# First full version: single-core cross-attention plus top-2 MoE FFN in raw Bass, with a software-pipelined attention phase and hand-written semaphores across all engines

A Trainium2 kernel in raw Bass, reviewed for correctness before it was run.

## The reference

~~~python
import numpy as np
import jax
import jax.numpy as jnp
def _softmax(x, axis=-1):
    return jax.nn.softmax(x, axis=axis)
def _gelu(x):
    return jax.nn.gelu(x, approximate=True)
def _silu(x):
    return jax.nn.silu(x)
def _sigmoid(x):
    return jax.nn.sigmoid(x)
def _layernorm(x, axis=-1, eps=1e-05):
    m = jnp.mean(x, axis=axis, keepdims=True)
    v = jnp.var(x, axis=axis, keepdims=True)
    return (x - m) / jnp.sqrt(v + eps)
def _scatter_add(tgt, idx, src, axis=0):
    return tgt.at[idx].add(src)
def _segment_sum(src, seg, n):
    return jax.ops.segment_sum(src, seg, n)
kernel_name = 'mk_xattn_ffn_d1_seqx_r8_feebc7'
def setup_inputs(seed: int=0):
    np.random.seed(seed)
    _w = jnp.asarray
    def _rec_inputs():
        import jax
        import jax.numpy as jnp
        _rk = jax.random.key(seed)
        x = 7.22e-05 + 1 * jax.random.normal(jax.random.fold_in(_rk, 1), (64, 128, 128), jnp.float32)
        _lenS = 128 - jax.random.randint(jax.random.fold_in(_rk, 7), (64,), 0, max(1, 128 // 4) + 1, jnp.int32)
        _lenS2 = 77 - jax.random.randint(jax.random.fold_in(_rk, 8), (64,), 0, max(1, 77 // 4) + 1, jnp.int32)
        _ctx_768P = jax.random.normal(jax.random.fold_in(_rk, 11), (64, 16, 96), jnp.float32)
        _ctx_768c = jax.random.dirichlet(jax.random.fold_in(_rk, 511), 0.3 * jnp.ones((16,), jnp.float32), (64, 77))
        _ctx_768t = jnp.einsum('bsk,bkd->bsd', _ctx_768c, _ctx_768P)
        _ctx_768t = _ctx_768t * jax.lax.rsqrt(jnp.mean(jnp.square(_ctx_768t)) + 1e-12) * 0.953939
        ctx_768 = -7.36909e-05 + 0.999899 * (_ctx_768t + 0.3 * jax.random.normal(jax.random.fold_in(_rk, 611), (64, 77, 96), jnp.float32))
        return (x, ctx_768)
    x, ctx_768 = _rec_inputs()
    def _L0_xattn_setup():
        import jax, jax.numpy as jnp
        import numpy as np
        NUM_HEADS = 16
        HEAD_DIM = 64
        INNER = NUM_HEADS * HEAD_DIM
        QUERY_DIM = 128
        CONTEXT_DIM = 96
        SCALE = HEAD_DIM ** (-0.5)
        key = jax.random.key(seed)
        ks = jax.random.split(key, 6)
        B, NQ, NKV = (8, 128, 256)
        query = jax.random.normal(ks[0], (B, NQ, QUERY_DIM), dtype=jnp.float32)
        context = jax.random.normal(ks[1], (B, NKV, CONTEXT_DIM), dtype=jnp.float32)
        w_q = jax.random.normal(ks[2], (QUERY_DIM, INNER), dtype=jnp.float32) * QUERY_DIM ** (-0.5)
        w_kv = jax.random.normal(ks[3], (CONTEXT_DIM, 2 * INNER), dtype=jnp.float32) * CONTEXT_DIM ** (-0.5)
        w_out = jax.random.normal(ks[4], (INNER, QUERY_DIM), dtype=jnp.float32) * INNER ** (-0.5)
        b_out = jax.random.normal(ks[5], (QUERY_DIM,), dtype=jnp.float32) * 0.01
        return {'query': query, 'context': context, 'w_q': w_q, 'w_kv': w_kv, 'w_out': w_out, 'b_out': b_out}
    _L0_xattn_all = _L0_xattn_setup()
    _L0_xattn_in = {k: v for k, v in _L0_xattn_all.items() if k in ('w_q', 'w_kv', 'w_out', 'b_out')}
    del _L0_xattn_all
    def _L0_ffn_setup():
        import jax, jax.numpy as jnp
        import numpy as np
        H = 128
        I = 176
        E = 8
        TOPK = 2
        ROUTING_SCALE = 1.0
        W_STD = 0.02
        key = jax.random.key(seed)
        ks = jax.random.split(key, 8)
        x = jax.random.normal(ks[0], (2, 128, H), dtype=jnp.float32)
        router_w = jax.random.normal(ks[1], (E, H), dtype=jnp.float32) * W_STD
        w1 = jax.random.normal(ks[2], (E, I, H), dtype=jnp.float32) * W_STD
        w2 = jax.random.normal(ks[3], (E, H, I), dtype=jnp.float32) * W_STD
        w3 = jax.random.normal(ks[4], (E, I, H), dtype=jnp.float32) * W_STD
        sw1 = jax.random.normal(ks[5], (I, H), dtype=jnp.float32) * W_STD
        sw2 = jax.random.normal(ks[6], (H, I), dtype=jnp.float32) * W_STD
        sw3 = jax.random.normal(ks[7], (I, H), dtype=jnp.float32) * W_STD
        return {'x': x, 'router_w': router_w, 'w1': w1, 'w2': w2, 'w3': w3, 'sw1': sw1, 'sw2': sw2, 'sw3': sw3}
    _L0_ffn_all = _L0_ffn_setup()
    _L0_ffn_in = {k: v for k, v in _L0_ffn_all.items() if k in ('router_w', 'w1', 'w2', 'w3', 'sw1', 'sw2', 'sw3')}
    del _L0_ffn_all
    return {'x': x, 'ctx_768': ctx_768, 'L0_xattn_w_q': _L0_xattn_in['w_q'], 'L0_xattn_w_kv': _L0_xattn_in['w_kv'], 'L0_xattn_w_out': _L0_xattn_in['w_out'], 'L0_xattn_b_out': _L0_xattn_in['b_out'], 'L0_ffn_router_w': _L0_ffn_in['router_w'], 'L0_ffn_w1': _L0_ffn_in['w1'], 'L0_ffn_w2': _L0_ffn_in['w2'], 'L0_ffn_w3': _L0_ffn_in['w3'], 'L0_ffn_sw1': _L0_ffn_in['sw1'], 'L0_ffn_sw2': _L0_ffn_in['sw2'], 'L0_ffn_sw3': _L0_ffn_in['sw3']}
def reference(x, ctx_768, L0_xattn_w_q, L0_xattn_w_kv, L0_xattn_w_out, L0_xattn_b_out, L0_ffn_router_w, L0_ffn_w1, L0_ffn_w2, L0_ffn_w3, L0_ffn_sw1, L0_ffn_sw2, L0_ffn_sw3):
    import jax
    import jax.numpy as jnp
    def _L0_xattn_ref(query, context, w_q, w_kv, w_out, b_out):
        import jax, jax.numpy as jnp
        import numpy as np
        NUM_HEADS = 16
        HEAD_DIM = 64
        INNER = NUM_HEADS * HEAD_DIM
        QUERY_DIM = 128
        CONTEXT_DIM = 96
        SCALE = HEAD_DIM ** (-0.5)
        B, NQ, _ = query.shape
        NKV = context.shape[1]
        q = query @ w_q
        kv = context @ w_kv
        k, v = jnp.split(kv, 2, axis=-1)
        q = q.reshape(B, NQ, NUM_HEADS, HEAD_DIM).transpose(0, 2, 1, 3)
        k = k.reshape(B, NKV, NUM_HEADS, HEAD_DIM).transpose(0, 2, 1, 3)
        v = v.reshape(B, NKV, NUM_HEADS, HEAD_DIM).transpose(0, 2, 1, 3)
        scores = jnp.einsum('bhqd,bhkd->bhqk', q, k) * SCALE
        attn = jax.nn.softmax(scores, axis=-1)
        out = jnp.einsum('bhqk,bhkd->bhqd', attn, v)
        out = out.transpose(0, 2, 1, 3).reshape(B, NQ, INNER)
        return out @ w_out + b_out
    def _L0_ffn_ref(x, router_w, w1, w2, w3, sw1, sw2, sw3):
        import jax, jax.numpy as jnp
        import numpy as np
        H = 128
        I = 176
        E = 8
        TOPK = 2
        ROUTING_SCALE = 1.0
        W_STD = 0.02
        B, S, _ = x.shape
        x2 = x.reshape(-1, H)
        T = x2.shape[0]
        logits = x2 @ router_w.T
        scores = jax.nn.softmax(logits, axis=-1)
        _, idx = jax.lax.top_k(scores, TOPK)
        rw = jax.lax.stop_gradient(jnp.take_along_axis(logits, idx, axis=-1))
        rw = rw * ROUTING_SCALE
        gate = jnp.zeros((T, E), dtype=x2.dtype)
        gate = gate.at[jnp.arange(T)[:, None], idx].add(rw)
        moe_out = jnp.zeros_like(x2)
        for e in range(E):
            h = jax.nn.silu(x2 @ w1[e].T) * (x2 @ w3[e].T)
            y = h @ w2[e].T
            moe_out = moe_out + gate[:, e:e + 1] * y
        sh = jax.nn.silu(x2 @ sw1.T) * (x2 @ sw3.T)
        moe_out = moe_out + sh @ sw2.T
        return moe_out.reshape(B, S, H)
    x = x + _L0_xattn_ref(_layernorm(x, axis=-1), ctx_768, L0_xattn_w_q, L0_xattn_w_kv, L0_xattn_w_out, L0_xattn_b_out)
    x = x + _L0_ffn_ref(_layernorm(x, axis=-1), L0_ffn_router_w, L0_ffn_w1, L0_ffn_w2, L0_ffn_w3, L0_ffn_sw1, L0_ffn_sw2, L0_ffn_sw3)
    return x
_drawn_inputs = setup_inputs
def setup_inputs(seed=0):
    import zlib
    import numpy as np
    out = dict(_drawn_inputs(seed))
    spreads = {}
    factors = {'L0_xattn_b_out': 5.546,
     'L0_ffn_router_w': 8.0,
     'L0_ffn_w1': 8.0,
     'L0_ffn_w2': 8.0,
     'L0_ffn_w3': 8.0,
     'L0_ffn_sw1': 8.0,
     'L0_ffn_sw2': 8.0,
     'L0_ffn_sw3': 8.0}
    for name, (base, spread) in spreads.items():
        noise = np.random.default_rng([zlib.crc32(name.encode()), seed]).standard_normal(out[name].shape)
        drawn = base * np.exp(spread * noise) if base else spread * noise
        out[name] = jnp.asarray(drawn.astype(out[name].dtype))
    for name, factor in factors.items():
        out[name] = (out[name] * factor).astype(out[name].dtype)
    return out
~~~

## The kernel

A first version; none has passed the check yet.

The kernel keeps all of x resident in SBUF. It folds the q and k projections into one matrix per head, then runs a skewed pipeline over 64 batches in which scores, softmax, P·V, output projection and the next layernorm overlap. Precision is held by hi/lo splits in float32r and fp16, with V rescaled by powers of two. A second phase runs the router, an exact top-2 gate and the experts, with the shared expert packed into the same 13 chunks of 128. Every ordering is a counted semaphore, with a static prologue and epilogue around a dynamic loop.

~~~python
import numpy as np
import concourse.bass as bass
from concourse import mybir
from contextlib import ExitStack
NB, NQ, D = 64, 128, 128
NK, DC = 77, 96
H, DH = 16, 64
E, I, TOPK = 8, 176, 2
GB = 4
NG = NB // GB
HK = H * NK
KR = 96
FU = (E + 1) * I
FC = -(-FU // 128)
FP = FC * 128
SP = [(0, 6), (6, 12), (12, 16)]
OP = [(0, 6), (6, 11), (11, 16)]
GR = 16
EPS = 1e-5
VBOOST = 128.0
TINY = 2.0 ** -60
BIG = 3.0e38
def program(nc, x_d, ctx_d, ctxflat_d, wq_d, wk_d, wv_d, wo_d, bo_d, rw_d, w1_d, w3_d, w2_d, sel_d,
            ident_d, rank_d, out_d):
    F, R, HF, BF, U = (mybir.dt.float32, mybir.dt.float32r, mybir.dt.float16, mybir.dt.bfloat16,
                       mybir.dt.uint32)
    ACT, ALU, AX = mybir.ActivationFunctionType, mybir.AluOpType, mybir.AxisListType
    ds = bass.ds
    stack = ExitStack()
    with stack:
        def sb(name, shape, dt=F):
            return stack.enter_context(nc.sbuf_tensor(name, shape, dt))
        def bank(name):
            return stack.enter_context(nc.psum_tensor(name, [128, 512], F))
        def sem(name):
            return stack.enter_context(nc.semaphore(name))
        X = sb("X", [128, NB, D])
        ctx_raw = sb("ctx_raw", [DC, NB * NK])
        a_hi = sb("a_hi", [128, H * D], R)
        a_lo = sb("a_lo", [128, H * D], R)
        wv_hi = sb("wv_hi", [DC, H * DH], R)
        wv_lo = sb("wv_lo", [DC, H * DH], R)
        wo = sb("wo", [128, 8, D])
        G = sb("G", [128, 2 * GB, H, NK])
        cg_hi = sb("cg_hi", [DC, GB * NK], R)
        cg_lo = sb("cg_lo", [DC, GB * NK], R)
        cv_hi = sb("cv_hi", [DC, 2, NK], R)
        cv_lo = sb("cv_lo", [DC, 2, NK], R)
        xln = sb("xln", [128, 2, D])
        xT = sb("xT", [128, 2, NQ])
        P = sb("P", [128, 2, HK])
        pt_hi = sb("pt_hi", [128, 2, H * NQ], HF)
        pt_lo = sb("pt_lo", [128, 2, H * NQ], HF)
        v_hi = sb("v_hi", [KR, 2, H, DH + 1], HF)
        v_lo = sb("v_lo", [KR, 2, H, DH + 1], HF)
        O = sb("O", [128, 2, H * DH])
        OT = sb("OT", [128, 2, 8, NQ])
        xb = sb("xb", [128, 2, D])
        bo = sb("bo", [128, D])
        top = sb("top", [128, 2, H])
        rec = sb("rec", [128, 2, H])
        bn = sb("bn", [128, 6])
        mv = sb("mv", [128, 2, 2])
        ve = sb("ve", [128, 4])
        rstd = sb("rstd", [128, 2])
        half = sb("half", [128, 4])
        ident = sb("ident", [128, 128])
        w1_hi = sb("w1_hi", [128, FP], R)
        w1_lo = sb("w1_lo", [128, FP], R)
        w3_hi = sb("w3_hi", [128, FP], R)
        w3_lo = sb("w3_lo", [128, FP], R)
        rw = sb("rw", [128, E])
        rw_hi = sb("rw_hi", [128, E], R)
        rw_lo = sb("rw_lo", [128, E], R)
        sel = sb("sel", [128, FP], BF)
        amax = sb("amax", [128, 2])
        amall = sb("amall", [128, 2])
        sc = sb("sc", [128, 8])
        rank = sb("rank", [128, GB, E])
        wq_raw = O[0:DH, :, :].rearrange("p a n -> p (a n)")
        wk_raw = OT[0:DH, :, :, :].rearrange("p a c n -> p (a c n)")
        P_flat = P[:, :, :].rearrange("p a n -> p (a n)")
        wv_raw, wo_raw = P_flat[0:DC, 0:H * DH], P_flat[:, H * DH:2 * H * DH]
        w1_raw = pt_hi[:, :, :].rearrange("p a n -> p (a n)").bitcast(F)
        w3_raw = pt_lo[:, :, :].rearrange("p a n -> p (a n)").bitcast(F)
        G_flat = G[:, :, :, :].rearrange("p b h k -> p (b h k)")
        NF = NB * NK * DC // 128
        flat = G_flat[:, GB * HK:GB * HK + NF]
        w2 = P_flat[:, 0:FP].rearrange("p (c n) -> p c n", c=FC)
        NT = GB * NQ
        hid = G_flat[:, 0:FC * NT].rearrange("p (c n) -> p c n", c=FC)
        silu = G_flat[:, FC * NT:FC * NT + 2 * NT].rearrange("p (c n) -> p c n", c=2)
        gated = G_flat[:, (FC + 2) * NT:(FC + 4) * NT].rearrange("p (c n) -> p c n", c=2)
        x2T_hi, x2T_lo = a_hi, a_lo
        y2 = O[:, :, :].rearrange("p a n -> p (a n)")
        x2 = y2[:, 0:NT].rearrange("p (b n) -> p b n", b=GB)
        lgT = y2[0:E, NT:2 * NT]
        small = y2[:, 2 * NT:4 * NT]
        gate_rows = OT[:, 0, :, :].rearrange("p c n -> p (c n)")[:, 0:GB * 128]\
            .rearrange("p (b n) -> p b n", b=GB)
        gT = sb("gT", [128, 2 * NT], BF)
        SB = [bank(f"S{p}") for p in range(3)]
        QB = [bank(f"Q{p}") for p in range(2)]
        WB = [bank(f"W{p}") for p in range(3)]
        names = ("ld_x0 ld_x1 ld_x2 ld_ctx ld_flat ld_qk ld_wv ld_wo ld_w1 ld_w3 ld_rw ld_id ld_sel ld_w2 ld_bo "
                 "ld_rank st_out amax_done amax_all scale_step wv_lo_done wo_done a_mm a_hi_done a_lo_done wv_hi_done "
                 "w1_hi_done w3_hi_done rw_hi_done w_lo_done half_set ones_set pt_zero "
                 "s_S s_V s_G s_O s_PT s_T s_out s_xT "
                 "a_G a_Vhi a_exp a_PThi a_T a_xT a_cg a_cv "
                 "d_max d_sub d_Vlo d_rec d_On d_PTlo d_res d_bn d_aggr d_xln d_cg d_cv p_ve p_rstd p_xb "
                 "b_x2T b_lgT b_lg b_gT b_a b_b b_g b_y "
                 "c_x2hi c_lgT c_gT c_silu v_x2lo v_bn v_aggr v_x2 v_gate v_step v_gated v_hid v_out q_rstd q_ve gt_zero").split()
        s = {n: sem(n) for n in names}
        FIRST, LOOP0, LOOP1, LAST = -4, 4, NB - GB, NB
        def on(t, lo, hi):
            return not isinstance(t, int) or lo <= t < hi
        def at_slot(t, *which):
            return isinstance(t, int) and t in which
        def wait(eng, name, value):
            if not isinstance(value, int) or value > 0:
                eng.wait_ge(s[name], value)
        def apart(eng):
            eng.wait_ge(s["ld_id"], 16)
        def slots(eng, slot):
            for t in range(FIRST, LOOP0):
                slot(t, t % GB)
            with eng.Fori(1, LOOP1 // GB) as g:
                for j in range(GB):
                    slot(g * GB + j, j)
            for t in range(LOOP1, LAST + 1):
                slot(t, t % GB)
        block = stack.enter_context(nc.Block())
        @block.sync
        def _(sp):
            sp.dma_start(wk_raw[:, 0:H * DC], wk_d).then_inc(s["ld_qk"], 16)
            sp.dma_start(wq_raw, wq_d).then_inc(s["ld_qk"], 16)
            sp.dma_start(ctx_raw[:, 0:GB * NK], ctx_d[:, 0:GB * NK]).then_inc(s["ld_ctx"], 16)
            sp.dma_start(ident[:, :], ident_d).then_inc(s["ld_id"], 16)
            sp.dma_start(X[:, 0:GB, :], x_d[:, 0:GB, :]).then_inc(s["ld_x0"], 16)
            sp.dma_start(flat, ctxflat_d).then_inc(s["ld_flat"], 16)
            sp.dma_start(wv_raw, wv_d).then_inc(s["ld_wv"], 16)
            sp.dma_start(wo_raw, wo_d).then_inc(s["ld_wo"], 16)
            sp.dma_start(bo[:, :], bo_d).then_inc(s["ld_bo"], 16)
            sp.dma_start(ctx_raw[:, GB * NK:], ctx_d[:, GB * NK:]).then_inc(s["ld_ctx"], 16)
            sp.dma_start(w1_raw[:, 0:FP], w1_d).then_inc(s["ld_w1"], 16)
            sp.dma_start(w3_raw[:, 0:FP], w3_d).then_inc(s["ld_w3"], 16)
            sp.dma_start(rw[:, :], rw_d).then_inc(s["ld_rw"], 16)
            sp.dma_start(rank[:, :, :], rank_d).then_inc(s["ld_rank"], 16)
            sp.dma_start(X[:, GB:2 * GB, :], x_d[:, GB:2 * GB, :]).then_inc(s["ld_x1"], 16)
            sp.dma_start(X[:, 2 * GB:, :], x_d[:, 2 * GB:, :]).then_inc(s["ld_x2"], 16)
            sp.wait_ge(s["s_PT"], 4 * NB)
            sp.dma_start(w2, w2_d).then_inc(s["ld_w2"], 16)
            with sp.Fori(0, NG) as g:
                sp.wait_ge(s["v_out"], g + 1)
                sp.dma_start(out_d[:, ds(g * GB, GB), :], X[:, ds(g * GB, GB), :]).then_inc(s["st_out"], 16)
            sp.wait_ge(s["st_out"], 16 * NG)
        @block.gpsimd
        def _(pool):
            pool.dma_start(sel[:, :], sel_d).then_inc(s["ld_sel"], 16)
            pool.memset(half[:, :], -0.5).then_inc(s["half_set"], 1)
            for c in range(2):
                pool.wait_ge(s["amax_done"], c + 1)
                nc.gpsimd.partition_all_reduce(amall[:, c:c + 1], amax[:, c:c + 1], 128,
                                               bass.bass_isa.ReduceOp.max).then_inc(s["amax_all"], 1)
            pool.wait_ge(s["ld_bo"], 16)
            pool.wait_ge(s["half_set"], 1)
            def slot(t, j):
                if on(t, -2, NB - 2):
                    wait(pool, "d_aggr", t + 3)
                    apart(pool)
                    pool.tensor_scalar(ve[:, 0:1], mv[:, j % 2, 1:2], EPS, 1.0, ALU.add, ALU.mult).then_inc(s["p_ve"], 1)
                    pool.wait_ge(s["p_ve"], t + 3)
                    pool.tensor_tensor(rstd[:, j % 2:j % 2 + 1], ve[:, 0:1], half[:, 0:1], ALU.pow).then_inc(s["p_rstd"], 1)
                if on(t, 0, NB):
                    if isinstance(t, int):
                        pool.wait_ge(s[("ld_x0", "ld_x1", "ld_x2")[min(t // GB, 2)]], 16)
                    wait(pool, "d_res", t - 1)
                    pool.tensor_tensor(xb[:, j % 2:j % 2 + 1, :], X[:, ds(t, 1), :], bo[:, :].rearrange("p (a n) -> p a n", a=1),
                                       ALU.add).then_inc(s["p_xb"], 1)
            slots(pool, slot)
            with pool.Fori(0, NG) as g:
                pool.wait_ge(s["v_aggr"], g + 1)
                apart(pool)
                pool.tensor_scalar(ve[:, 0:4], small[:, 1:2 * GB:2], EPS, 1.0, ALU.add, ALU.mult).then_inc(s["q_ve"], 1)
                pool.wait_ge(s["q_ve"], g + 1)
                pool.tensor_tensor(small[:, 8:8 + GB], ve[:, 0:4], half[:, :], ALU.pow).then_inc(s["q_rstd"], 1)
        @block.scalar
        def _(act):
            for q in range(4):
                act.wait_ge(s["a_mm"], q + 1)
                act.activation(a_hi[0:DC, q * 512:(q + 1) * 512], [*SB, QB[0]][q][0:DC, :], ACT.Copy,
                               scale=DH ** -0.5).then_inc(s["a_hi_done"], 1)
            def slot(t, j):
                if on(t, FIRST, NB - GB) and j == 0:
                    if isinstance(t, int):
                        act.wait_ge(s["ld_ctx"], 16 if t == FIRST else 32)
                    wait(act, "s_G", 4 * (t + 4))
                    apart(act)
                    act.activation(cg_hi[:, :], ctx_raw[:, ds((t + 4) * NK, GB * NK)], ACT.Copy).then_inc(s["a_cg"], 1)
                if on(t, -1, NB - 1):
                    wait(act, "s_V", 2 * t)
                    apart(act)
                    act.activation(cv_hi[:, (j + 1) % 2, :], ctx_raw[:, ds((t + 1) * NK, NK)], ACT.Copy).then_inc(s["a_cv"], 1)
                def v_high(k):
                    wait(act, "s_V", 2 * t + k + 1)
                    if k == 0:
                        wait(act, "s_O", 3 * (t - 1))
                    act.activation(v_hi[0:NK, j % 2, 8 * k:8 * k + 8, 0:DH],
                                   WB[k][0:NK, :].rearrange("p (h n) -> p h n", h=8), ACT.Copy).then_inc(s["a_Vhi"], 1)
                def exps(p):
                    lo, hi = SP[p]
                    wait(act, "d_sub", 3 * t + p + 1)
                    act.activation(P[:, j % 2, lo * NK:hi * NK], P[:, j % 2, lo * NK:hi * NK], ACT.Exp).then_inc(s["a_exp"], 1)
                def g_out(k):
                    wait(act, "s_G", 4 * (t + 4) + k + 1)
                    if k == 0 and j == 0:
                        wait(act, "s_S", 3 * t)
                    half_ = (t // GB + 1) % 2 if isinstance(t, int) else ((t + 4) // GB) % 2
                    apart(act)
                    act.activation(G[:, ds(half_ * GB, GB), 4 * j + k, :],
                                   WB[(2, 0, 1, 2)[k]][:, 0:GB * NK].rearrange("p (b n) -> p b n", b=GB),
                                   ACT.Copy).then_inc(s["a_G"], 1)
                def pt_high(c):
                    wait(act, "s_PT", 4 * t + c + 1)
                    if c == 0:
                        wait(act, "s_O", 3 * (t - 1))
                        if at_slot(t, 0, 1):
                            act.wait_ge(s["pt_zero"], 1)
                    act.activation(pt_hi[0:NK, j % 2, c * 512:(c + 1) * 512], QB[(5 * j + c) % 2][0:NK, :],
                                   ACT.Copy).then_inc(s["a_PThi"], 1)
                def oT(k):
                    wait(act, "s_T", 2 * (t - 1) + k + 1)
                    wait(act, "s_out", t - 2)
                    act.activation(OT[:, (j + 1) % 2, 4 * k:4 * k + 4, :],
                                   WB[k][:, :].rearrange("p (c n) -> p c n", c=4), ACT.Copy).then_inc(s["a_T"], 1)
                now, gon, old = on(t, 0, NB), on(t, FIRST, NB - GB), on(t, 1, NB + 1)
                if now:
                    v_high(0); exps(0); v_high(1); exps(1)
                if gon:
                    g_out(0)
                if now:
                    exps(2)
                if gon:
                    g_out(1)
                if now:
                    pt_high(0)
                if gon:
                    g_out(2)
                if now:
                    pt_high(1)
                if gon:
                    g_out(3)
                if old:
                    oT(0); oT(1)
                if now:
                    pt_high(2); pt_high(3)
                if on(t, -1, NB - 1):
                    wait(act, "s_xT", t + 2)
                    wait(act, "s_S", 3 * t)
                    act.activation(xT[:, (j + 1) % 2, :], QB[(5 * j + 4) % 2][:, 0:NQ], ACT.Copy).then_inc(s["a_xT"], 1)
                if at_slot(t, FIRST):
                    act.wait_ge(s["scale_step"], 6)
                    act.wait_ge(s["ld_wv"], 16)
                    act.activation(wv_hi[:, :], wv_raw, ACT.Copy, scale=sc[0:DC, 4:5]).then_inc(s["wv_hi_done"], 1)
                    act.wait_ge(s["ld_wo"], 16)
                    act.activation(wo[:, :, :], wo_raw.rearrange("p (c n) -> p c n", c=8), ACT.Copy,
                                   scale=sc[:, 5:6]).then_inc(s["wo_done"], 1)
                    for w, (hi, raw) in {"w1": (w1_hi, w1_raw), "w3": (w3_hi, w3_raw)}.items():
                        act.wait_ge(s["ld_" + w], 16)
                        act.activation(hi[:, :], raw[:, 0:FP], ACT.Copy).then_inc(s[w + "_hi_done"], 1)
                    act.wait_ge(s["ld_rw"], 16)
                    act.activation(rw_hi[:, :], rw[:, :], ACT.Copy).then_inc(s["rw_hi_done"], 1)
            slots(act, slot)
            def x2_high(g):
                act.wait_ge(s["b_x2T"], g + 1)
                wait(act, "b_b", FC * (g - 1))
                apart(act)
                act.activation(x2T_hi[:, ds(g % 2 * NT, NT)], QB[1][:, :], ACT.Copy).then_inc(s["c_x2hi"], 1)
            def logits_out(g):
                act.wait_ge(s["b_lgT"], g + 1)
                act.activation(lgT, QB[1][0:E, :], ACT.Copy).then_inc(s["c_lgT"], 1)
            def gates_out(g):
                act.wait_ge(s["b_gT"], g + 1)
                apart(act)
                act.activation(gT[:, ds(g % 2 * NT, NT)], QB[1][:, :], ACT.Copy).then_inc(s["c_gT"], 1)
            def chunk(g, c):
                act.wait_ge(s["b_a"], FC * g + c + 1)
                wait(act, "v_gated", FC * g + max(c - 1, 0))
                act.activation(silu[:, c % 2, :], SB[c % 2][:, :], ACT.Silu).then_inc(s["c_silu"], 1)
            def group(g, more):
                for c in range(FC):
                    chunk(g, c)
                    if more and c == 3:
                        x2_high(g + 1)
                    if more and c == 5:
                        logits_out(g + 1)
                    if more and c == 11:
                        gates_out(g + 1)
            act.wait_ge(s["s_S"], 3 * NB)
            x2_high(0)
            logits_out(0)
            gates_out(0)
            group(0, True)
            with act.Fori(1, NG - 1) as g:
                group(g, True)
            group(NG - 1, False)
        @block.vector
        def _(dve):
            dve.wait_ge(s["ld_flat"], 16)
            dve.tensor_reduce(amax[:, 0:1], flat, AX.X, ALU.max, apply_absolute_value=True).then_inc(s["amax_done"], 1)
            dve.memset(amax[:, 1:2], 0.0).then_inc(s["scale_step"], 1)
            dve.wait_ge(s["scale_step"], 1)
            dve.wait_ge(s["ld_wv"], 16)
            dve.tensor_reduce(amax[0:DC, 1:2], wv_raw, AX.X, ALU.max, apply_absolute_value=True).then_inc(s["amax_done"], 1)
            for q in range(4):
                dve.wait_ge(s["a_hi_done"], q + 1)
                dve.scalar_tensor_tensor(a_lo[0:DC, q * 512:(q + 1) * 512], [*SB, QB[0]][q][0:DC, :], DH ** -0.5,
                                         a_hi[0:DC, q * 512:(q + 1) * 512].bitcast(F), ALU.mult,
                                         ALU.subtract).then_inc(s["a_lo_done"], 1)
            dve.wait_ge(s["amax_all"], 2)
            dve.tensor_scalar(sc[:, 0:2], amall[:, :], TINY, None, ALU.max).then_inc(s["scale_step"], 1)
            dve.wait_ge(s["scale_step"], 2)
            dve.tensor_scalar(sc[:, 2:4].bitcast(U), sc[:, 0:2].bitcast(U), 0x7F800000, None,
                              ALU.bitwise_and).then_inc(s["scale_step"], 1)
            dve.wait_ge(s["scale_step"], 3)
            dve.tensor_scalar(sc[:, 5:6], sc[:, 2:3], sc[:, 3:4], 1.0 / VBOOST, ALU.mult, ALU.mult).then_inc(s["scale_step"], 1)
            dve.reciprocal(sc[:, 6:8], sc[:, 2:4]).then_inc(s["scale_step"], 1)
            dve.wait_ge(s["scale_step"], 5)
            dve.tensor_scalar(sc[:, 4:5], sc[:, 6:7], sc[:, 7:8], VBOOST, ALU.mult, ALU.mult).then_inc(s["scale_step"], 1)
            dve.memset(v_lo[:, :, :, :], 0.0).then_inc(s["ones_set"], 1)
            dve.memset(v_hi[:, :, :, :], 1.0).then_inc(s["ones_set"], 1)
            def slot(t, j):
                if on(t, FIRST, NB - GB) and j == 0:
                    wait(dve, "a_cg", t // GB + 2 if isinstance(t, int) else (t + 8) // GB)
                    dve.tensor_tensor(cg_lo[:, :], ctx_raw[:, ds((t + 4) * NK, GB * NK)], cg_hi[:, :].bitcast(F),
                                      ALU.subtract).then_inc(s["d_cg"], 1)
                if on(t, -1, NB - 1):
                    wait(dve, "a_cv", t + 2)
                    dve.tensor_tensor(cv_lo[:, (j + 1) % 2, :], ctx_raw[:, ds((t + 1) * NK, NK)],
                                      cv_hi[:, (j + 1) % 2, :].bitcast(F), ALU.subtract).then_inc(s["d_cv"], 1)
                    wait(dve, "p_rstd", t + 2)
                    wait(dve, "s_xT", t)
                    k = (j + 1) % 2
                    dve.tensor_scalar(xln[:, k:k + 1, :], X[:, ds(t + 1, 1), :], mv[:, k, 0:1], rstd[:, k:k + 1],
                                      ALU.subtract, ALU.mult).then_inc(s["d_xln"], 1)
                def piece_max(p):
                    lo, hi = SP[p]
                    wait(dve, "s_S", 3 * t + p + 1)
                    dve.tensor_reduce(top[:, j % 2, lo:hi], SB[p][:, 0:(hi - lo) * NK].rearrange("p (h k) -> p h k", k=NK),
                                      AX.X, ALU.max).then_inc(s["d_max"], 1)
                def piece_sub(p):
                    lo, hi = SP[p]
                    wait(dve, "d_max", 3 * t + p + 1)
                    if p == 0:
                        wait(dve, "s_PT", 4 * (t - 1))
                        if at_slot(t, 0, 1):
                            dve.wait_ge(s["wv_lo_done"], 1)
                            dve.wait_ge(s["wo_done"], 1)
                    dve.tensor_tensor(P[:, j % 2, lo * NK:hi * NK].rearrange("p (h k) -> p h k", k=NK),
                                      SB[p][:, 0:(hi - lo) * NK].rearrange("p (h k) -> p h k", k=NK),
                                      top[:, j % 2, lo:hi].unsqueeze(2).broadcast_to([128, hi - lo, NK]),
                                      ALU.subtract).then_inc(s["d_sub"], 1)
                def v_low(k):
                    wait(dve, "a_Vhi", 2 * t + k + 1)
                    dve.tensor_tensor(v_lo[0:NK, j % 2, 8 * k:8 * k + 8, 0:DH],
                                      WB[k][0:NK, :].rearrange("p (h n) -> p h n", h=8),
                                      v_hi[0:NK, j % 2, 8 * k:8 * k + 8, 0:DH], ALU.subtract).then_inc(s["d_Vlo"], 1)
                def piece(p):
                    lo, hi = OP[p]
                    return SB[p][:, 0:(hi - lo) * (DH + 1)].rearrange("p (h n) -> p h n", n=DH + 1)
                def sums(p):
                    lo, hi = OP[p]
                    wait(dve, "s_O", 3 * (t - 1) + p + 1)
                    dve.reciprocal(rec[:, (j + 1) % 2, lo:hi].unsqueeze(2), piece(p)[:, :, DH:DH + 1]).then_inc(s["d_rec"], 1)
                def normed(p):
                    lo, hi = OP[p]
                    wait(dve, "d_rec", 3 * (t - 1) + p + 1)
                    wait(dve, "s_T", 2 * (t - 2))
                    dve.tensor_tensor(O[:, (j + 1) % 2, lo * DH:hi * DH].rearrange("p (h n) -> p h n", n=DH),
                                      piece(p)[:, :, 0:DH],
                                      rec[:, (j + 1) % 2, lo:hi].unsqueeze(2).broadcast_to([128, hi - lo, DH]),
                                      ALU.mult).then_inc(s["d_On"], 1)
                def pt_low(c):
                    wait(dve, "a_PThi", 4 * t + c + 1)
                    dve.tensor_tensor(pt_lo[0:NK, j % 2, c * 512:(c + 1) * 512], QB[(5 * j + c) % 2][0:NK, :],
                                      pt_hi[0:NK, j % 2, c * 512:(c + 1) * 512], ALU.subtract).then_inc(s["d_PTlo"], 1)
                if on(t, 0, NB):
                    piece_max(0); piece_max(1); piece_sub(0); piece_max(2); piece_sub(1); piece_sub(2)
                    v_low(0); v_low(1)
                if on(t, 1, NB + 1):
                    sums(0); sums(1); normed(0); sums(2); normed(1); normed(2)
                if on(t, 0, NB):
                    pt_low(0); pt_low(1); pt_low(2)
                if on(t, -2, NB - 2):
                    if isinstance(t, int):
                        dve.wait_ge(s[("ld_x0", "ld_x1", "ld_x2")[min((t + 2) // GB, 2)]], 16)
                    dve.bn_stats(bn[:, :], X[:, ds(t + 2, 1), :].rearrange("p a n -> p (a n)")).then_inc(s["d_bn"], 1)
                    dve.wait_ge(s["d_bn"], t + 3)
                    apart(dve)
                    dve.bn_aggr(mv[:, j % 2, :], bn[:, :]).then_inc(s["d_aggr"], 1)
                if on(t, 1, NB + 1):
                    wait(dve, "s_out", t)
                    wait(dve, "p_xb", t)
                    dve.tensor_tensor(X[:, ds(t - 1, 1), :], WB[2][:, 0:D].rearrange("p (a n) -> p a n", a=1),
                                      xb[:, (j + 1) % 2:(j + 1) % 2 + 1, :], ALU.add).then_inc(s["d_res"], 1)
                if on(t, 0, NB):
                    pt_low(3)
                if at_slot(t, FIRST):
                    dve.wait_ge(s["wv_hi_done"], 1)
                    dve.scalar_tensor_tensor(wv_lo[:, :], wv_raw, sc[0:DC, 4:5], wv_hi[:, :].bitcast(F), ALU.mult,
                                             ALU.subtract).then_inc(s["wv_lo_done"], 1)
                    for w, hi, lo, raw in (("w1", w1_hi, w1_lo, w1_raw), ("w3", w3_hi, w3_lo, w3_raw)):
                        dve.wait_ge(s[w + "_hi_done"], 1)
                        dve.tensor_tensor(lo[:, :], raw[:, 0:FP], hi[:, :].bitcast(F), ALU.subtract).then_inc(s["w_lo_done"], 1)
                    dve.wait_ge(s["rw_hi_done"], 1)
                    dve.tensor_tensor(rw_lo[:, :], rw[:, :], rw_hi[:, :].bitcast(F), ALU.subtract).then_inc(s["w_lo_done"], 1)
                    dve.wait_ge(s["w_lo_done"], 3)
                    dve.memset(pt_hi[64:KR, :, :], 0.0)
                    dve.memset(pt_lo[64:KR, :, :], 0.0).then_inc(s["pt_zero"], 1)
            slots(dve, slot)
            steps = []
            def step(ins, g):
                ins.then_inc(s["v_step"], 1)
                steps.append(1)
                dve.wait_ge(s["v_step"], g * STEPS + len(steps))
            STEPS = 16
            def norm(g):
                wait(dve, "b_x2T", g)
                for i in range(GB):
                    dve.bn_stats(small[:, 16 + 6 * i:22 + 6 * i],
                                 X[:, ds(g * GB + i, 1), :].rearrange("p a n -> p (a n)")).then_inc(s["v_bn"], 1)
                dve.wait_ge(s["v_bn"], GB * (g + 1))
                apart(dve)
                for i in range(GB):
                    last = dve.bn_aggr(small[:, 2 * i:2 * i + 2], small[:, 16 + 6 * i:22 + 6 * i])
                last.then_inc(s["v_aggr"], 1)
                dve.wait_ge(s["v_aggr"], g + 1)
                dve.wait_ge(s["q_rstd"], g + 1)
                for i in range(GB):
                    last = dve.tensor_scalar(x2[:, i:i + 1, :], X[:, ds(g * GB + i, 1), :], small[:, 2 * i:2 * i + 1],
                                             small[:, 8 + i:9 + i], ALU.subtract, ALU.mult)
                last.then_inc(s["v_x2"], 1)
            def x2_low(g):
                dve.wait_ge(s["c_x2hi"], g + 1)
                dve.tensor_tensor(x2T_lo[:, ds(g % 2 * NT, NT)], QB[1][:, :], x2T_hi[:, ds(g % 2 * NT, NT)].bitcast(F),
                                  ALU.subtract).then_inc(s["v_x2lo"], 1)
            def gates(g):
                steps.clear()
                dve.wait_ge(s["b_lg"], g + 1)
                at = [64 + 32 * i for i in range(8)]
                tile = lambda n: small[:, at[n]:at[n] + GB * E].rearrange("p (b e) -> p b e", e=E)
                one = lambda n: small[:, 48 + 4 * n:52 + 4 * n]
                wide = lambda n: one(n).unsqueeze(2).broadcast_to([128, GB, E])
                lg, eq, pick, pick2, rest = tile(0), tile(1), tile(2), tile(3), tile(4)
                step(dve.tensor_copy(lg, QB[1][:, 0:GB * E].rearrange("p (b e) -> p b e", e=E)), g)
                def largest(of, into):
                    step(dve.tensor_reduce(one(0), of, AX.X, ALU.max), g)
                    step(dve.tensor_tensor(eq, of, wide(0), ALU.is_equal), g)
                    step(dve.tensor_tensor(eq, eq, rank[:, :, :], ALU.mult), g)
                    step(dve.tensor_reduce(one(1), eq, AX.X, ALU.max), g)
                    step(dve.tensor_tensor(into, eq, wide(1), ALU.is_equal), g)
                largest(lg, pick)
                step(dve.scalar_tensor_tensor(rest, pick, -BIG, lg, ALU.mult, ALU.add), g)
                largest(rest, pick2)
                step(dve.tensor_tensor(pick, pick, pick2, ALU.add), g)
                step(dve.tensor_tensor(pick, pick, lg, ALU.mult), g)
                wait(dve, "b_gT", g)
                part, down = tile(5), tile(6)
                hi, mid, lo = (gate_rows[:, :, GR * n:GR * n + E] for n in range(3))
                bf = small[:, at[7]:at[7] + GB * E // 2].bitcast(BF).rearrange("p (b e) -> p b e", e=E)
                step(dve.tensor_copy(bf, pick), g)
                step(dve.tensor_copy(hi, bf), g)
                assert len(steps) == STEPS
                dve.tensor_tensor(part, pick, hi, ALU.subtract).then_inc(s["v_gate"], 1)
                dve.wait_ge(s["v_gate"], 5 * g + 1)
                dve.tensor_copy(bf, part).then_inc(s["v_gate"], 1)
                dve.wait_ge(s["v_gate"], 5 * g + 2)
                dve.tensor_copy(mid, bf).then_inc(s["v_gate"], 1)
                dve.wait_ge(s["v_gate"], 5 * g + 3)
                dve.tensor_tensor(down, part, mid, ALU.subtract).then_inc(s["v_gate"], 1)
                dve.wait_ge(s["v_gate"], 5 * g + 4)
                dve.tensor_copy(lo, down).then_inc(s["v_gate"], 1)
            def chunk(g, c):
                dve.wait_ge(s["c_silu"], FC * g + c + 1)
                dve.wait_ge(s["b_g"], FC * g + c + 1)
                dve.tensor_tensor(gated[:, c % 2, :], WB[c % 2][:, :], silu[:, c % 2, :], ALU.mult).then_inc(s["v_gated"], 1)
                dve.wait_ge(s["v_gated"], FC * g + c + 1)
                dve.wait_ge(s["b_b"], FC * g + c + 1)
                wait(dve, "b_y", FC * (g - 1) + c + 1)
                dve.tensor_tensor(hid[:, c, :], (SB[2], QB[0])[c % 2][:, :], gated[:, c % 2, :], ALU.mult).then_inc(s["v_hid"], 1)
            def group(g, more):
                for c in range(FC):
                    chunk(g, c)
                    if more and c == 1:
                        norm(g + 1)
                    if more and c == 3:
                        x2_low(g + 1)
                    if more and c == 8:
                        gates(g + 1)
                    if c == 0:
                        if not isinstance(g, int) or g > 0:
                            result(g - 1)
            def result(g):
                dve.wait_ge(s["b_y"], FC * (g + 1))
                dve.tensor_tensor(X[:, ds(g * GB, GB), :], WB[2][:, :].rearrange("p (b n) -> p b n", b=GB),
                                  X[:, ds(g * GB, GB), :], ALU.add).then_inc(s["v_out"], 1)
            dve.wait_ge(s["s_out"], NB)
            dve.memset(gate_rows, 0.0).then_inc(s["gt_zero"], 1)
            dve.wait_ge(s["gt_zero"], 1)
            dve.memset(gate_rows[:, :, E:E + 1], 1.0).then_inc(s["gt_zero"], 1)
            dve.wait_ge(s["ld_rank"], 16)
            dve.wait_ge(s["d_res"], NB)
            norm(0)
            x2_low(0)
            dve.wait_ge(s["gt_zero"], 2)
            gates(0)
            group(0, True)
            with dve.Fori(1, NG - 1) as g:
                group(g, True)
            group(NG - 1, False)
            result(NG - 1)
        @block.tensor
        def _(pe):
            pe.wait_ge(s["ld_qk"], 32)
            for q in range(4):
                for i in range(4):
                    h = 4 * q + i
                    last = pe.matmul([*SB, QB[0]][q][0:DC, i * D:(i + 1) * D], wk_raw[:, h * DC:(h + 1) * DC],
                                     wq_raw[:, h * D:(h + 1) * D], start=True, stop=True)
                last.then_inc(s["a_mm"], 1)
            pe.wait_ge(s["a_lo_done"], 4)
            pe.wait_ge(s["ld_id"], 16)
            def three(out, w_hi, w_lo, m_hi, m_lo):
                pe.matmul(out, w_hi, m_hi, start=True, stop=False)
                pe.matmul(out, w_hi, m_lo, start=False, stop=False)
                return pe.matmul(out, w_lo, m_hi, start=False, stop=True)
            def slot(t, j):
                def scores():
                    wait(pe, "a_xT", t + 1)
                    wait(pe, "a_G", 4 * (t - j) + 16)
                    half_ = (t // GB) % 2 if isinstance(t, int) else (t // GB) % 2
                    for p, (lo, hi) in enumerate(SP):
                        wait(pe, "d_On", 3 * (t - 2) + p + 1)
                        pe.matmul(SB[p][:, 0:(hi - lo) * NK], xT[:, j % 2, :],
                                  G_flat[:, ds((half_ * GB + j) * HK + lo * NK, (hi - lo) * NK)],
                                  start=True, stop=True).then_inc(s["s_S"], 1)
                def values(k):
                    wait(pe, "d_cv", t + 1)
                    wait(pe, "a_T", 2 * (t - 2) + k + 1)
                    if at_slot(t, 0):
                        pe.wait_ge(s["wv_lo_done"], 1)
                        pe.wait_ge(s["a_G"], 16)
                    cols = slice(k * 512, (k + 1) * 512)
                    three(WB[k][0:NK, :], cv_hi[:, j % 2, :], cv_lo[:, j % 2, :], wv_hi[:, cols],
                          wv_lo[:, cols]).then_inc(s["s_V"], 1)
                def g_piece(k):
                    if k == 0:
                        wait(pe, "d_cg", t // GB + 2 if isinstance(t, int) else (t + 8) // GB)
                        wait(pe, "d_res", t - 1)
                        wait(pe, "a_G", 4 * (t + 4))
                    elif k < 3:
                        if on(t, 0, NB):
                            wait(pe, "d_Vlo", 2 * t + k)
                    else:
                        wait(pe, "a_G", 4 * (t + 4) + 1)
                    h = 4 * j + k
                    three(WB[(2, 0, 1, 2)[k]][:, 0:GB * NK], a_hi[0:DC, h * D:(h + 1) * D], a_lo[0:DC, h * D:(h + 1) * D],
                          cg_hi[:, :], cg_lo[:, :]).then_inc(s["s_G"], 1)
                def pv(p):
                    lo, hi = OP[p]
                    b = (j + 1) % 2
                    if on(t, 0, NB):
                        wait(pe, "d_sub", 3 * t + p + 1)
                    else:
                        wait(pe, "d_On", 3 * (t - 2) + p + 1)
                    if p == 0:
                        wait(pe, "d_PTlo", 4 * t)
                        wait(pe, "d_Vlo", 2 * t)
                        if at_slot(t, 1):
                            pe.wait_ge(s["ones_set"], 2)
                    for i, h in enumerate(range(lo, hi)):
                        out = SB[p][:, i * (DH + 1):(i + 1) * (DH + 1)]
                        ph, pl = (w[0:KR, b, h * NQ:(h + 1) * NQ] for w in (pt_hi, pt_lo))
                        pe.matmul(out, ph, v_hi[:, b, h, :], start=True, stop=False)
                        pe.matmul(out, ph, v_lo[:, b, h, :], start=False, stop=False)
                        last = pe.matmul(out, pl, v_hi[:, b, h, :], start=False, stop=True)
                    last.then_inc(s["s_O"], 1)
                def p_turn(c):
                    wait(pe, "a_exp", 3 * t + (1, 2, 2, 3)[c])
                    if c == 0:
                        wait(pe, "d_PTlo", 4 * t)
                    elif c == 1:
                        wait(pe, "a_xT", t + 1)
                    else:
                        wait(pe, "d_PTlo", 4 * t + c - 1)
                    for i in range(4):
                        h = 4 * c + i
                        last = pe.transpose(QB[(5 * j + c) % 2][0:NK, i * NQ:(i + 1) * NQ],
                                            P[:, j % 2, h * NK:(h + 1) * NK], ident[:, :])
                    last.then_inc(s["s_PT"], 1)
                def o_turn(k):
                    wait(pe, "d_On", 3 * (t - 1) + k + 2)
                    if on(t, FIRST, NB - GB):
                        wait(pe, "a_G", 4 * (t + 4) + k + 2)
                    elif on(t, 0, NB):
                        wait(pe, "d_Vlo", 2 * t + k + 1)
                    else:
                        wait(pe, "a_T", 2 * (t - 2) + k + 1)
                    for i in range(4):
                        c = 4 * k + i
                        last = pe.transpose(WB[k][:, i * NQ:(i + 1) * NQ], O[:, (j + 1) % 2, c * 128:(c + 1) * 128], ident[:, :])
                    last.then_inc(s["s_T"], 1)
                def project():
                    wait(pe, "a_T", 2 * t)
                    if on(t, FIRST, NB - GB):
                        wait(pe, "a_G", 4 * (t + 4) + 4)
                    else:
                        wait(pe, "d_res", t - 1)
                    if at_slot(t, 1):
                        pe.wait_ge(s["wo_done"], 1)
                    for c in range(8):
                        last = pe.matmul(WB[2][:, 0:D], OT[:, (j + 1) % 2, c, :], wo[:, c, :], start=(c == 0), stop=(c == 7))
                    last.then_inc(s["s_out"], 1)
                now, gon, old = on(t, 0, NB), on(t, FIRST, NB - GB), on(t, 1, NB + 1)
                if now:
                    scores(); values(0); values(1)
                if gon:
                    g_piece(0)
                if old:
                    pv(0); pv(1); pv(2)
                if gon:
                    g_piece(1)
                if now:
                    p_turn(0)
                if gon:
                    g_piece(2)
                if now:
                    p_turn(1)
                if gon:
                    g_piece(3)
                if old:
                    o_turn(0); o_turn(1)
                if now:
                    p_turn(2)
                if old:
                    project()
                if now:
                    p_turn(3)
                if on(t, -1, NB - 1):
                    wait(pe, "d_xln", t + 2)
                    wait(pe, "d_PTlo", 4 * t + 3)
                    pe.transpose(QB[(5 * j + 4) % 2][:, 0:NQ], xln[:, (j + 1) % 2, :], ident[:, :]).then_inc(s["s_xT"], 1)
            slots(pe, slot)
            def x2_turn(g):
                pe.wait_ge(s["v_x2"], g + 1)
                wait(pe, "c_gT", g)
                for i in range(GB):
                    last = pe.transpose(QB[1][:, i * NQ:(i + 1) * NQ], x2[:, i, :], ident[:, :])
                last.then_inc(s["b_x2T"], 1)
            def logits(g):
                pe.wait_ge(s["v_x2lo"], g + 1)
                at = ds(g % 2 * NT, NT)
                three(QB[1][0:E, :], rw_hi[:, :], rw_lo[:, :], x2T_hi[:, at], x2T_lo[:, at]).then_inc(s["b_lgT"], 1)
            def logits_turn(g):
                pe.wait_ge(s["c_lgT"], g + 1)
                apart(pe)
                for i in range(GB):
                    last = pe.transpose(QB[1][:, i * E:(i + 1) * E], lgT[:, i * NQ:(i + 1) * NQ], ident[0:E, 0:E])
                last.then_inc(s["b_lg"], 1)
            def gates_turn(g):
                pe.wait_ge(s["v_gate"], 5 * g + 5)
                for i in range(GB):
                    last = pe.transpose(QB[1][:, i * NQ:(i + 1) * NQ], gate_rows[:, i, :], ident[:, :])
                last.then_inc(s["b_gT"], 1)
            def up(g, c):
                at, cols = ds(g % 2 * NT, NT), slice(c * 128, (c + 1) * 128)
                before = FC * g + max(c - 1, 0)
                wait(pe, "c_silu", before)
                three(SB[c % 2][:, :], w1_hi[:, cols], w1_lo[:, cols], x2T_hi[:, at], x2T_lo[:, at]).then_inc(s["b_a"], 1)
                if c == 0:
                    pe.wait_ge(s["c_gT"], g + 1)
                wait(pe, "v_gated", before)
                pe.matmul(WB[c % 2][:, :], sel[:, cols], gT[:, at], start=True, stop=True).then_inc(s["b_g"], 1)
                wait(pe, "v_hid", before)
                three((SB[2], QB[0])[c % 2][:, :], w3_hi[:, cols], w3_lo[:, cols], x2T_hi[:, at], x2T_lo[:, at]).then_inc(s["b_b"], 1)
            def down(g, c):
                pe.wait_ge(s["v_hid"], FC * g + c + 1)
                if c == 0:
                    wait(pe, "v_out", g)
                for i in range(GB):
                    last = pe.matmul(WB[2][:, i * D:(i + 1) * D], hid[:, c, i * NQ:(i + 1) * NQ], w2[:, c, :],
                                     start=(c == 0 and i == 0), stop=(c == FC - 1), skip_group_check=True)
                last.then_inc(s["b_y"], 1)
            def group(g, more):
                for c in range(FC):
                    up(g, c)
                    if c >= 2:
                        down(g, c - 2)
                    if more and c == 3:
                        x2_turn(g + 1)
                    if more and c == 5:
                        logits(g + 1)
                    if more and c == 7:
                        logits_turn(g + 1)
                    if more and c == 11:
                        gates_turn(g + 1)
                down(g, FC - 2)
                down(g, FC - 1)
            pe.wait_ge(s["w_lo_done"], 3)
            pe.wait_ge(s["ld_sel"], 16)
            pe.wait_ge(s["ld_w2"], 16)
            pe.wait_ge(s["d_PTlo"], 4 * NB)
            pe.wait_ge(s["a_T"], 2 * NB)
            pe.wait_ge(s["d_On"], 3 * NB)
            pe.wait_ge(s["d_res"], NB)
            x2_turn(0)
            logits(0)
            logits_turn(0)
            gates_turn(0)
            group(0, True)
            with pe.Fori(1, NG - 1) as g:
                group(g, True)
            group(NG - 1, False)
def kernel(x, ctx_768, L0_xattn_w_q, L0_xattn_w_kv, L0_xattn_w_out, L0_xattn_b_out, L0_ffn_router_w,
           L0_ffn_w1, L0_ffn_w2, L0_ffn_w3, L0_ffn_sw1, L0_ffn_sw2, L0_ffn_sw3):
    import concourse.bacc as bacc
    from concourse.bass_utils import run_bass_kernel_spmd
    f = np.float32
    x, ctx = np.asarray(x), np.asarray(ctx_768)
    wq, wkv, wout, bout = (np.asarray(a) for a in (L0_xattn_w_q, L0_xattn_w_kv, L0_xattn_w_out, L0_xattn_b_out))
    w1, w2, w3 = (np.asarray(a) for a in (L0_ffn_w1, L0_ffn_w2, L0_ffn_w3))
    sw1, sw2, sw3 = (np.asarray(a) for a in (L0_ffn_sw1, L0_ffn_sw2, L0_ffn_sw3))
    inner = H * DH
    pad = np.zeros((FP - FU, D), f)
    sel = np.zeros((128, FP), f)
    for part in range(3):
        for e in range(E + 1):
            if e < E or part == 0:
                sel[part * GR + e, e * I:(e + 1) * I] = 1.0
    rank = np.broadcast_to(np.arange(E, 0, -1, dtype=f), (128, GB, E))
    arrays = {
        "x": x.transpose(1, 0, 2),
        "ctxT": ctx.transpose(2, 0, 1).reshape(DC, NB * NK),
        "ctx_flat": ctx.reshape(128, -1),
        "wqT": wq.reshape(D, H, DH).transpose(2, 1, 0).reshape(DH, H * D),
        "wkT": wkv[:, :inner].reshape(DC, H, DH).transpose(2, 1, 0).reshape(DH, H * DC),
        "wv": wkv[:, inner:],
        "wo": wout.reshape(8, 128, D).transpose(1, 0, 2).reshape(128, 8 * D),
        "bo": np.broadcast_to(bout, (128, D)),
        "rwT": np.asarray(L0_ffn_router_w).T,
        "w1T": np.concatenate([w1.reshape(E * I, D), sw1, pad]).T,
        "w3T": np.concatenate([w3.reshape(E * I, D), sw3, pad]).T,
        "w2": np.concatenate([w2.transpose(0, 2, 1).reshape(E * I, D), sw2.T, pad]).reshape(FC, 128, D).transpose(1, 0, 2),
        "sel": sel, "ident": np.eye(128, dtype=f), "rank": rank,
    }
    arrays = {n: np.ascontiguousarray(a) for n, a in arrays.items()}
    nc = bacc.Bacc("TRN2", target_bir_lowering=False, num_devices=1)
    ins = [nc.dram_tensor(n + "_in", a.shape, mybir.dt.from_np(a.dtype), kind="ExternalInput").ap() for n, a in arrays.items()]
    out = nc.dram_tensor("y_out", (128, NB, D), mybir.dt.float32, kind="ExternalOutput").ap()
    program(nc, *ins, out)
    got = run_bass_kernel_spmd(nc, [{n + "_in": a for n, a in arrays.items()}], core_ids=[0])
    return got.results[0]["y_out"].transpose(1, 0, 2)
~~~

## The check

The check is the build for the chip, then a run in the instruction-level simulator with its race detector on. The run must end, and the outputs must be finite and agree with the reference within bounds. The ways it can end:

A. it passes
B. a data race: two accesses to the same memory (SBUF, PSUM or DRAM) that nothing orders, a PSUM bank conflict among them
C. a semaphore race: a wait that different increments can meet, or an increment or clear that is not ordered with a wait and can change what the wait sees
D. deadlock or hang: instructions wait on each other for ever, whether the build finds the cycle, the simulator stops, or the run times out
E. NaN or inf turns up in an output or on the way
F. wrong values: finite, but they differ from the reference by more than the check allows
G. a read of memory that was never written or still holds another tile's data, or an access out of bounds
H. the build refuses the kernel: no space, an operand or instruction that the hardware rules do not allow, or a check of the builder such as low-precision accumulation
I. the chip stops the program with an error

## The review, before the run

**Space.** The SBUF tensors sum to about 211,920 bytes per partition, under the roughly 208 KiB (212,992) that the Trainium skill's SBUF page gives as usable. It is tight, but small alignment padding fits. PSUM uses exactly eight banks. About 88 semaphores are declared.

**QB banks.** Use index 5t+c alternates between the two banks. `p_turn` waits `d_PTlo` 4t, `a_xT` t+1, `d_PTlo` 4t+1 and 4t+2, and the xT transpose waits 4t+3. Each wait covers the reader two uses back. `pt_low` waits `a_PThi`, so ACT and DVE never share a bank. Safe.

**SB banks.** scores → max/sub → pv → sums/normed → next scores is closed by `d_sub` and `d_On`. At t=1 the `d_On` wait is empty, but `a_xT` ≥ 2 follows slot 0's `exps(2)` in ACT order. Safe.

**WB banks.** values, g_piece, o_turn and project are chained by `a_T`, `d_Vlo`, `a_G` and `d_res`. The edges at t=0, 1, 60 and 64 hold. Safe.

**Deadlock.** Walking the PE, ACT, DVE and Pool orders of one slot finds no cycle. In phase 2, FC=13 is odd, and the `max(c - 1, 0)` counts still cover the bank reused across groups. `gates` makes 16 steps, which matches `STEPS`. Safe.

**Overlays.**
- `flat` sits in G half 1 and is read before `scale_step` reaches 6.
- `wv_raw` and `wo_raw` in P are guarded by `wv_lo_done` and `wo_done`.
- `w1_raw` and `w3_raw` are guarded by `w_lo_done` and `pt_zero`.
- `w2` is loaded after `s_PT` reaches 4·NB.

All safe.

**Uninitialised rows.** Rows 77–95 of pt are zeroed, and the same rows of v hold 1 or 0. ACT's first v_hi write follows the memset through `d_cv` → PE → `s_V`. Safe.

**Numerics.** The 1/8 scale, V×128 with wo/128, lowest-index tie-break, raw-logit gates and three-way bf16 gate split all match the reference. `down` starts the bank once and relies on cleared written-bits for the other columns, which is correct.

**Input loads: X.** This is the weak area. X arrives in three DMAs: batches 0–3 (`ld_x0`), 4–7 (`ld_x1`) and 8–63 (`ld_x2`). DVE waits only under `if isinstance(t, int)`, on index `min((t + 2) // GB, 2)`.
- The static prologue ends at t=3, where t+2=5 selects `ld_x1`.
- The Fori then runs t=4..59 with a non-integer t, so no load wait is emitted.
- At t=4 and 5 it reads batches 6 and 7, which `ld_x1` covers.
- At t=6, `dve.bn_stats(bn[:, :], X[:, ds(t + 2, 1), :]...)` reads batch 8, which the third DMA wrote.

The first wait on `ld_x2` comes at t=60, after the loop. Pool's guard stops at `ld_x0` in its prologue, and its loop reads of X inherit only what DVE waited for. ACT, PE and SP never wait on `ld_x2`. Later DMAs on the SP queue supply no earlier acquire either.

So the write of X[:, 8:64] is unordered with `bn_stats`, `xln`, the Pool `xb` add and the `d_res` write to X. The transfer is about 3.7 MB and probably lands in time, so values would look right. A happens-before race detector still has no edge between the two.

**Input loads: ctx.** `ld_ctx` serves two DMAs in flight together, and ACT waits for 16 at t=FIRST. The skill's DMA page says a later DMA's partial completions can fill such a count, and that one semaphore per in-flight slot is needed. If the simulator treats same-queue DMAs as unordered, this would be reported earlier as a semaphore race. If it orders a queue's increments, this wait passes. `ld_qk` waits for the full 32 and is sound.

**Least trust:** the `ld_x2` guard that is never traced inside or before the loop, then the `ld_ctx` threshold of 16.

Chances: A 5%, B 54%, C 24%, D 3%, E 1%, F 3%, G 3%, H 6%, I 1%.

Forecast: B

## The result

The version failed with a semaphore race.

~~~text
SemaphoreRace: Activation (I-262) waits for semaphore $103 ld_ctx >= 16, which can be met by SP (I-54) (incremented it to 16) and also by SP (I-61) (incremented it to 32): on hardware the wait may pass after either.
~~~

## The repair

A later version passed the same check. Against the failing version:

~~~diff
--- before.py
+++ after.py
@@ -102,7 +102,7 @@
         SB = [bank(f"S{p}") for p in range(3)]
         QB = [bank(f"Q{p}") for p in range(2)]
         WB = [bank(f"W{p}") for p in range(3)]
-        names = ("ld_x0 ld_x1 ld_x2 ld_ctx ld_flat ld_qk ld_wv ld_wo ld_w1 ld_w3 ld_rw ld_id ld_sel ld_w2 ld_bo "
+        names = ("ld_x0 ld_x1 ld_x2 ld_ctx ld_ctx_rest ld_flat ld_qk ld_wv ld_wo ld_w1 ld_w3 ld_rw ld_id ld_sel ld_w2 ld_bo "
                  "ld_rank st_out amax_done amax_all scale_step wv_lo_done wo_done a_mm a_hi_done a_lo_done wv_hi_done "
                  "w1_hi_done w3_hi_done rw_hi_done w_lo_done half_set ones_set pt_zero "
                  "s_S s_V s_G s_O s_PT s_T s_out s_xT "
@@ -120,7 +120,7 @@
             if not isinstance(value, int) or value > 0:
                 eng.wait_ge(s[name], value)
         def apart(eng):
-            eng.wait_ge(s["ld_id"], 16)
+            eng.nop(nofuse=True)
         def slots(eng, slot):
             for t in range(FIRST, LOOP0):
                 slot(t, t % GB)
@@ -141,7 +141,7 @@
             sp.dma_start(wv_raw, wv_d).then_inc(s["ld_wv"], 16)
             sp.dma_start(wo_raw, wo_d).then_inc(s["ld_wo"], 16)
             sp.dma_start(bo[:, :], bo_d).then_inc(s["ld_bo"], 16)
-            sp.dma_start(ctx_raw[:, GB * NK:], ctx_d[:, GB * NK:]).then_inc(s["ld_ctx"], 16)
+            sp.dma_start(ctx_raw[:, GB * NK:], ctx_d[:, GB * NK:]).then_inc(s["ld_ctx_rest"], 16)
             sp.dma_start(w1_raw[:, 0:FP], w1_d).then_inc(s["ld_w1"], 16)
             sp.dma_start(w3_raw[:, 0:FP], w3_d).then_inc(s["ld_w3"], 16)
             sp.dma_start(rw[:, :], rw_d).then_inc(s["ld_rw"], 16)
@@ -174,6 +174,8 @@
                 if on(t, 0, NB):
                     if isinstance(t, int):
                         pool.wait_ge(s[("ld_x0", "ld_x1", "ld_x2")[min(t // GB, 2)]], 16)
+                    if at_slot(t, LOOP0 - 1):
+                        pool.wait_ge(s["ld_x2"], 16)
                     wait(pool, "d_res", t - 1)
                     pool.tensor_tensor(xb[:, j % 2:j % 2 + 1, :], X[:, ds(t, 1), :], bo[:, :].rearrange("p (a n) -> p a n", a=1),
                                        ALU.add).then_inc(s["p_xb"], 1)
@@ -193,7 +195,7 @@
             def slot(t, j):
                 if on(t, FIRST, NB - GB) and j == 0:
                     if isinstance(t, int):
-                        act.wait_ge(s["ld_ctx"], 16 if t == FIRST else 32)
+                        act.wait_ge(s["ld_ctx" if t == FIRST else "ld_ctx_rest"], 16)
                     wait(act, "s_G", 4 * (t + 4))
                     apart(act)
                     act.activation(cg_hi[:, :], ctx_raw[:, ds((t + 4) * NK, GB * NK)], ACT.Copy).then_inc(s["a_cg"], 1)
@@ -394,6 +396,8 @@
                 if on(t, -2, NB - 2):
                     if isinstance(t, int):
                         dve.wait_ge(s[("ld_x0", "ld_x1", "ld_x2")[min((t + 2) // GB, 2)]], 16)
+                    if at_slot(t, LOOP0 - 1):
+                        dve.wait_ge(s["ld_x2"], 16)
                     dve.bn_stats(bn[:, :], X[:, ds(t + 2, 1), :].rearrange("p a n -> p (a n)")).then_inc(s["d_bn"], 1)
                     dve.wait_ge(s["d_bn"], t + 3)
                     apart(dve)
~~~

## Which parts matter

Each of these was run through the same check:

- the repair without its part at lines 123 to 123 (from `eng.wait_ge(s["ld_id"], 16)`) of the failing version: passed the check
- the repair without its part at lines 177 to 177 (from `wait(pool, "d_res", t - 1)`) of the failing version: passed the check
- the repair without its part at lines 397 to 397 (from `dve.bn_stats(bn[:, :], X[:, ds(t + 2, 1), :].rearrange("p a n -> p (a `) of the failing version: passed the check
- the repair without its part at lines 196 to 196 (from `act.wait_ge(s["ld_ctx"], 16 if t == FIRST else 32)`) of the failing version: deadlocked ("DeadlockException: Deadlock detected! / simulate(): machine quiescent with 10 timeline(s) still parked — deadlock: /   core 0 I-111: parked on SemWait { wait: SyncWait { sync_type: semaphore, id: 158, ant_name: Some("d_aggr"), wait_mode: sem_ge_imm, wait_value: Some(3), wait_reg: None }, receive_overhead_ns: 8 }")
- only the part of the repair at lines 105 to 105 (from `names = ("ld_x0 ld_x1 ld_x2 ld_ctx ld_flat ld_qk ld_wv ld_wo ld_w1 ld_`) of the failing version: failed with a semaphore race, as before
- only the part of the repair at lines 123 to 123 (from `eng.wait_ge(s["ld_id"], 16)`) of the failing version: failed with a semaphore race, as before

## Why

Two DMAs on the SP queue post to one semaphore.

- The third DMA loads batches 0–3: `sp.dma_start(ctx_raw[:, 0:GB * NK], ctx_d[:, 0:GB * NK]).then_inc(s["ld_ctx"], 16)`.
- The tenth loads the rest: `sp.dma_start(ctx_raw[:, GB * NK:], ctx_d[:, GB * NK:]).then_inc(s["ld_ctx"], 16)`.

No wait on SP stands between them, so both can be in flight at once. They are seven DMAs apart in code order, and I-54 and I-61 in the message are seven apart as well.

ACT tests the semaphore with `act.wait_ge(s["ld_ctx"], 16 if t == FIRST else 32)`. At t = −4 the threshold is 16 while 32 may already have been posted. The total of 16 is meant to say that the first piece has landed. The semaphore carries only a sum, so the second DMA's increments can also satisfy `>= 16`. The tool says this of I-262: it "can be met by SP (I-54) (incremented it to 16) and also by SP (I-61) (incremented it to 32)". The wait at t = 0 asks for 32, the full sum of both, and is not the one named.

Three parts of the repair form the cure: the new name `ld_ctx_rest`, the tenth DMA posting to it, and `act.wait_ge(s["ld_ctx" if t == FIRST else "ld_ctx_rest"], 16)`. Each semaphore then has a single DMA behind its 16, so each wait means one piece has landed. That puts the ordering in the wait itself and does more than silence the checker.

The runs support this, though none applies these three parts alone. The name by itself only declares a semaphore and failed as before.

Leaving out the ACT wait deadlocked. In code order:

- ACT opens slot 0 with the old wait, `ld_ctx` ≥ 32, but `ld_ctx` now stops at 16.
- DVE opens slot 0 with a wait for `a_cg` ≥ 0//4+2 = 2. ACT's second `a_cg` comes after its stuck wait.
- Pool opens slot 0 with `wait(pool, "d_aggr", t + 3)`, that is 3. DVE has posted `d_aggr` only in slots −2 and −1, and posts the third later in slot 0.

The parked wait in the message, `d_aggr` with value 3, is Pool's. Pool waits for DVE, DVE for ACT, and ACT for an increment that no longer exists.

The `apart` change has nothing to do with the fault. Without it the repair passed, and alone it failed as before.

The two added `ld_x2` waits, on Pool and DVE at slot 3, are each dispensable while the other stays. With only Pool's, DVE acquires it through `wait(dve, "p_xb", t)` in slot 4, before `bn_stats` reaches batch 8 in slot 6. With only DVE's, Pool acquires it through `d_aggr`.

No run left both out with the `ld_ctx` fault cured. Whether the missing `ld_x2` edge would have been reported as a data race is therefore unsettled.

The smallest repair the evidence points to is the three `ld_ctx_rest` parts, keeping at least one `ld_x2` wait for the loop's reads of batches 8 and up. The two runs that each dropped one `ld_x2` wait kept the `apart` change. Without the `apart` change it was run, and passed, only with both `ld_x2` waits.

## On a chip

The pattern can do harm. The Trainium skill's page "DMA: Bandwidth & Descriptors" says that when two DMAs in flight share a semaphore, the later one's early engine completions can fill the count, and that stale partitions were seen this way on trn2. Taken by itself, the wait at t = −4 would let `cg_hi` be made from `ctx_raw` before every partition of batches 0–3 had landed, though with six DMAs queued between the two the window may be rare. In the failing version `apart(act)` follows that wait and asks for `ld_id` ≥ 16, and the `ident` load is queued right after the first piece. The same page says an engine's increment lands only after that engine's earlier writes, so this second wait may cover the piece if the `ident` load uses every engine the piece used. That cover is incidental, the repair's `nop` would remove it, and no hardware run is shown.

## The review in hindsight

The review found the cause and chose another letter. It named `ld_ctx`, the two DMAs in flight and the threshold of 16, and gave the rule of one semaphore per in-flight slot. It then left the matter open: "If it orders a queue's increments, this wait passes." It gave no support for that branch. The DMA page it cited says that completion is not FIFO per issuing engine.

The code and that page were enough to see that this wait is ambiguous. Two `then_inc(s["ld_ctx"], 16)` stand with no wait on SP between them, and a consumer waits for 16 out of 32. The review's own contrast with `ld_qk`, which waits for the full 32, marked the difference. This wait also stands in ACT's first pipeline slot, t = −4, well before the `bn_stats` of slot 6 on which the forecast rested.

The `ld_x2` trace that led to B was careful. The wait really is missing before the loop, and the repair adds one on two engines. Whether the checker would have reported it is not known, because every run that got past the semaphore race kept at least one of the two.

## What to carry to other kernels

For every semaphore that more than one DMA increments, list the waits: a threshold below the total that transfers in flight together can bring it to does not say which of them landed. When one load is split into an early and a late piece, give each its own semaphore, or wait for the full sum. When an increment moves to a new semaphore, move every wait that counted on it too: leaving the old ACT wait in place deadlocked here.
